# A change to a kernel

A Trainium2 kernel in Tile for eight cores. Each change is traced through the code before it is run; then its result is given, and at the end why.

## The inputs

From the reference program:

~~~python
kernel_name = 'mk_xattn_ffn_d2_seqx_r8_ab98fc'
~~~

The reference program's inputs, by name, type and shape, before any split over the cores:

~~~text
x: bfloat16 [16, 56, 128]
ctx_1024: bfloat16 [16, 1500, 128]
L0_xattn_Wq: bfloat16 [128, 128]
L0_xattn_bq: bfloat16 [128]
L0_xattn_Wk: bfloat16 [128, 128]
L0_xattn_bk: bfloat16 [128]
L0_xattn_Wv: bfloat16 [128, 128]
L0_xattn_bv: bfloat16 [128]
L0_xattn_Wo: bfloat16 [128, 128]
L0_ffn_w_gate: bfloat16 [384, 128]
L0_ffn_w_up: bfloat16 [384, 128]
L0_ffn_w_down: bfloat16 [128, 384]
L1_xattn_Wq: bfloat16 [128, 128]
L1_xattn_Wk: bfloat16 [128, 128]
L1_xattn_Wv: bfloat16 [128, 128]
L1_xattn_gru_wih: bfloat16 [384, 128]
L1_xattn_gru_whh: bfloat16 [384, 128]
L1_xattn_gru_bih: bfloat16 [384]
L1_xattn_gru_bhh: bfloat16 [384]
L1_xattn_slot_norm_w: bfloat16 [128]
L1_xattn_input_norm_w: bfloat16 [128]
L1_ffn_Wg: bfloat16 [8, 128, 512]
L1_ffn_Wu: bfloat16 [8, 128, 512]
L1_ffn_Wd: bfloat16 [8, 512, 128]
~~~

## The kernel

This version passes the check below. Parts that the changes do not touch are left out, as marked.

~~~python
import concourse.bass as bass
import concourse.bass_isa as bass_isa
import concourse.tile as tile
from concourse import mybir
F32 = mybir.dt.float32
BF = mybir.dt.bfloat16
I16 = mybir.dt.int16
U16 = mybir.dt.uint16
I32 = mybir.dt.int32
AX = mybir.AxisListType
OP = mybir.AluOpType
AF = mybir.ActivationFunctionType
ET = mybir.EngineType
GROUPS = [list(range(8))]
B, N, M, D = 2, 56, 1500, 128
NT = B * N
CP, CC = 125, 12
QMAX = 32767.0
S0 = 8 ** -0.5
S1 = 128 ** -0.5
LARGE = 1e28
BOOST = (1.0, 0.0)
QB = 10.0
WARM = 5
FILL = (0.07, 0.15, 8.0)
PEC = (3, 6, 9, 11)
MAGIC, NA, NB = 0x5F376908, 1.5008789, 1.5000006
EPS_HI = 9.98377799987793e-07
EPS_LO = 1e-6 - EPS_HI
ALL8 = ("core_a", "core_b", "hbm")
class Sched:
    LAT = {("V", "V"): 0.13, ("P", "P"): 0.0, ("A", "A"): 0.17, ("G", "G"): 0.1}
    LAT1 = {("V", "V"): 0.18, ("P", "P"): 0.0, ("A", "A"): 0.17, ("G", "G"): 0.1, ("V", "P"): 0.15, ("A", "P"): 0.17, ("A", "V"): 0.15,
            ("V", "A"): 0.14, ("G", "V"): 0.09, ("V", "G"): 0.18}
    def __init__(self, lats=None):
        self.lats = lats or self.LAT
        self.ops, self.wr, self.rd, self.base = [], {}, {}, 0.0
    def op(self, eng, dur, fn, r=(), w=(), t0=0.0, boost=0.0):
        i = len(self.ops)
        deps = set()
        for k in r:
            deps.update(self.wr.get(k, ()))
        for k in w:
            deps.update(self.wr.get(k, ()))
            deps.update(self.rd.get(k, ()))
        for k in w:
            self.wr[k], self.rd[k] = [i], []
        for k in r:
            self.rd.setdefault(k, []).append(i)
        deps.discard(i)
        self.ops.append(dict(e=eng, d=dur, f=fn, deps=deps, t0=t0, boost=boost + self.base))
    def lat(self, a, b):
        return self.lats.get((a["e"], b["e"]), 0.2)
    def run(self, fill=None):
        n = len(self.ops)
        succ = [[] for _ in range(n)]
# ... lines 57 to 66 left out
        for i in avail:
            ready[i] = self.ops[i]["t0"]
        order = []
        while avail:
            best = None
            for i in avail:
                o = self.ops[i]
                st = max(ready[i], free.get(o["e"], 0.0))
                if best is None or st < best:
                    best = st
            engs = {self.ops[i]["e"] for i in avail if max(ready[i], free.get(self.ops[i]["e"], 0.0)) <= best + 1e-9}
# ... lines 78 to 90 left out
            for j in succ[i]:
                left[j] -= 1
                ready[j] = max(ready.get(j, self.ops[j]["t0"]), end + self.lat(o, self.ops[j]))
                if left[j] == 0:
                    avail.append(j)
        order.sort(key=lambda q: (self.ops[q]["st"], q))
        done, out = set(), []
        def put(q):
            if q in done:
                return
            done.add(q)
            for d in sorted(self.ops[q]["deps"]):
                put(d)
            out.append(q)
# ... lines 105 to 107 left out
        for q in out:
            o = self.ops[q]
            if fill is not None and o["e"] == "P":
                at = max(at, fill[3])
                while o["st"] - at > fill[2]:
# ... lines 113 to 118 left out
def dv(n, mode=1.0):
    return 0.062 + n / 960.0 / mode
def ap_(n):
    return 0.051 + n / 1200.0
def as_(n):
    return 0.093 + n / 1200.0
def gp(n):
    return 0.1 + n / 550.0
def mm(n, k=1):
    return 0.06 + k * max(0.05, n / 1400.0)
def input_shard_spec():
    return {
        "x": (ALL8, None, None),
        "ctx_1024": (ALL8, None, None),
        "L0_ffn_w_gate": (ALL8, None),
        "L0_ffn_w_up": (ALL8, None),
        "L0_ffn_w_down": (ALL8, None),
    }
def kernel(tc, ins, outs):
    nc = tc.nc
    vec, act, pool_e, pe, sp = nc.vector, nc.scalar, nc.gpsimd, nc.tensor, nc.sync
    ins = {k: v[tuple(slice(None) for _ in v.shape)] for k, v in ins.items()}
    out = outs[0][:, :, :]
    with tc.sbuf_pool(name="const", bufs=1) as cst:
        act.preload_act_table(AF.Exp)
        x_sb = cst.tile([NT, D], BF, name="x_sb")
        ctx = cst.tile([CP, B, CC, D], BF, name="ctx")
        wsm = cst.tile([128, 7, 128], BF, name="wsm")
        rows = cst.tile([4, 128], BF, name="rows")
# ... lines 148 to 156 left out
        lw = cst.tile([48, 3, 128], BF, name="lw")
# ... lines 158 to 164 left out
        wgru = cst.tile([128, 6, 128], BF, name="wgru")
        sp.dma_start(out=wgru[:, 0:3], in_=ins["L1_xattn_gru_wih"].rearrange("(c p) h -> p c h", p=128))
        sp.dma_start(out=wgru[:, 3:6], in_=ins["L1_xattn_gru_whh"].rearrange("(c p) h -> p c h", p=128))
        brow = cst.tile([6, 128], BF, name="brow")
        sp.dma_start(out=brow[0:3, :], in_=ins["L1_xattn_gru_bih"].rearrange("(c p) -> c p", p=128))
        sp.dma_start(out=brow[3:6, :], in_=ins["L1_xattn_gru_bhh"].rearrange("(c p) -> c p", p=128))
        mg = cst.tile([128, 8, 512], BF, name="mg")
        mu = cst.tile([128, 8, 512], BF, name="mu")
        md = cst.tile([128, 8, 4, 128], BF, name="md")
# ... lines 174 to 178 left out
        def T(shape, dt, name):
            return cst.tile(shape, dt, name=name)
        idb, idf = T([128, 128], BF, "idb"), T([128, 128], F32, "idf")
        m16, hmask = T([128, 16], F32, "m16"), T([128, 8], F32, "hmask")
        mx, warm = T([128, 1], F32, "mx"), T([128, 1], F32, "warm")
        V4L = CC * 128
        v4 = [T([128, 4 * V4L + 32], BF, f"v4_{b}") for b in range(B)]
        onesm, ones = T([128, 160], BF, "onesm"), T([128, 128], BF, "ones")
        ctxT = [T([128, CC, 128], BF, f"ctxT{b}") for b in range(B)]
        kT = T([128, B, CC, 128], BF, "kT")
        cols, wT = T([128, 4], F32, "cols"), T([128, 4, 128], BF, "wT")
        qbd = T([128, B, 8, N], BF, "qbd")
        oT = T([128, NT], BF, "oT")
# ... lines 192 to 200 left out
        def rsqrt(S, v, p, k, r, w, boost=0.0):
            uid[0] += 1
            n = f"rq{uid[0]}"
            ti, y, hw, t = T([p, k], I32, n + "i"), T([p, k], F32, n + "y"), T([p, k], F32, n + "w"), T([p, k], F32, n + "t")
            S.op("V", 0.07, lambda: vec.tensor_scalar(out=ti[:], in0=v.bitcast(I32), scalar1=1, scalar2=None,
                                                      op0=OP.logical_shift_right), r=[r], w=[n + "i"], boost=boost)
            S.op("V", 0.07, lambda: vec.tensor_scalar(out=hw[:], in0=v, scalar1=-0.5, scalar2=None, op0=OP.mult),
                 r=[r], w=[n + "w"], boost=boost)
            S.op("V", 0.07, lambda: vec.tensor_scalar(out=y[:].bitcast(I32), in0=ti[:], scalar1=-1.0, scalar2=float(MAGIC),
                                                      op0=OP.mult, op1=OP.add), r=[n + "i"], w=[n + "y"], boost=boost)
            for j, c in enumerate((NA, NB)):
                if k == 1:
                    S.op("V", 0.07, lambda: vec.scalar_tensor_tensor(out=t[:], in0=y[:], scalar=hw[:, 0:1], in1=y[:],
                                                                     op0=OP.mult, op1=OP.mult),
                         r=[n + "y", n + "w"], w=[n + "t"], boost=boost)
                else:
                    S.op("V", 0.07, lambda: vec.tensor_tensor(out=t[:], in0=y[:], in1=hw[:], op=OP.mult),
                         r=[n + "y", n + "w"], w=[n + "t"], boost=boost)
                    S.op("V", 0.07, lambda: vec.tensor_tensor(out=t[:], in0=t[:], in1=y[:], op=OP.mult),
                         r=[n + "y"], w=[n + "t"], boost=boost)
                S.op("V", 0.07, lambda c=c: vec.scalar_tensor_tensor(out=y[:], in0=t[:], scalar=c, in1=y[:], op0=OP.add,
                                                                     op1=OP.mult),
                     r=[n + "t"], w=[n + "y"] + ([w] if j else []), boost=boost)
            return y
        def center(S, src, dst, r, w, wr, name, both=False):
            k = 2 if both else 1
            st, mv, ve = T([NT, 6], F32, name + "_st"), T([NT, 2], F32, name + "_mv"), T([NT, k], F32, name + "_ve")
            S.op("V", 0.2, lambda: vec.bn_stats(out=st[:], in_=src[:]), r=[r], w=[f"{name}st"])
            S.op("V", 0.075, lambda: vec.bn_aggr(out=mv[:], in_=st[:]), r=[f"{name}st"], w=[f"{name}mv"])
            S.op("V", 0.07, lambda: vec.tensor_scalar(out=ve[:, 0:1], in0=mv[:, 1:2], scalar1=1e-5, scalar2=None, op0=OP.add),
                 r=[f"{name}mv"], w=[name + "vea"])
            if both:
                S.op("V", 0.07, lambda: vec.tensor_scalar(out=ve[:, 1:2], in0=mv[:, 1:2], scalar1=1.0 + 1e-6, scalar2=1e-11,
                                                          op0=OP.mult, op1=OP.add), r=[f"{name}mv"], w=[name + "veb"])
            S.op("V", 0.0, None, r=[name + "vea", name + "veb"], w=[name + "ve"])
            y = rsqrt(S, ve[:], NT, k, name + "ve", wr)
            S.op("V", 0.2, lambda: vec.tensor_scalar(out=dst[:], in0=src[:], scalar1=mv[:, 0:1], scalar2=None,
                                                     op0=OP.subtract), r=[r, f"{name}mv"], w=[w])
            return y
        def cp(eng, out_, in_):
            (act.copy if eng == "A" else vec.tensor_copy)(out_, in_)
        def vmul(out_, in0, s1, s2=None, op0=OP.mult, op1=None):
            if op1 is None:
                vec.tensor_scalar(out=out_, in0=in0, scalar1=s1, scalar2=s2, op0=op0)
            else:
                vec.tensor_scalar(out=out_, in0=in0, scalar1=s1, scalar2=s2, op0=op0, op1=op1)
        with tc.psum_pool(name="psA", bufs=1) as psA:
            SC = [psA.tile([128, 2, 512], F32, name=f"sc{i}", bufs=1) for i in range(3)]
            TR = psA.tile([128, 512], F32, name="tr", bufs=1)
            o_ps = psA.tile([128, 512], F32, name="o", bufs=1)
            S = Sched(Sched.LAT1)
            for k, t0 in (("x", 2.0), ("ctx00", 2.9), ("Wq", 3.2), ("Wk", 3.3), ("ctx01", 5.3), ("Wv", 5.3), ("bq", 4.6),
                          ("ctx1", 5.4), ("lw", 6.2), ("rows", 7.4), ("Wo", 8.0), ("L1w", 8.5), ("gru", 9.0), ("brow", 10.0)):
                S.op("D", 0.0, None, w=[k], t0=t0)
            def mk_id():
                pool_e.memset(idb[:], 1.0)
                pool_e.affine_select(out=idb[:], in_=idb[:], pattern=[[-1, 128]], compare_op=OP.is_equal, fill=0.0,
                                     base=0, channel_multiplier=1)
            S.op("G", 0.4, mk_id, w=["idb"], t0=1.95, boost=50)
            def mk_m16():
                pool_e.memset(m16[:], 1.0)
                pool_e.affine_select(out=m16[:], in_=m16[:], pattern=[[-8, 16]], compare_op=OP.is_ge, fill=0.0,
                                     base=0, channel_multiplier=1)
                pool_e.affine_select(out=m16[:], in_=m16[:], pattern=[[8, 16]], compare_op=OP.is_ge, fill=0.0,
                                     base=7, channel_multiplier=-1)
                pool_e.tensor_tensor(out=hmask[:], in0=m16[:, 0:8], in1=m16[:, 8:16], op=OP.add)
                pool_e.memset(mx[:], 0.0)
                pool_e.tensor_copy(out=idf[:], in_=idb[:])
            S.op("G", 0.9, mk_m16, r=["idb"], w=["m16", "idf", "mx"], boost=40)
            def mk_ones():
                vec.memset(onesm[:], 0.0)
                vec.memset(onesm[:].rearrange("p (j x) -> p j x", x=40)[:, :, 0:8], 1.0)
                vec.memset(ones[:], 1.0)
                vec.memset(dcol[:], 1.0 / D)
                for b in range(B):
                    vec.memset(ctxT[b][:, :, 125:128], 0.0)
                    vec.memset(pnT[b][:, :, 125:128], 0.0)
            S.op("V", 0.4, mk_ones, w=["ones"], boost=50)
            def v4z(eng, b, g):
                eng.memset(v4[b][:, 0:4 * V4L].bitcast(F32).rearrange("p (j x) -> p j x", j=4)[:, :, 256 * g:256 * g + 256], 0.0)
            for g in range(3):
                S.op("G", 0.9, lambda g=g: v4z(pool_e, 0, g), r=["idf"] + ([f"v40{g - 1}m"] if g else []), w=[f"v40{g}m"], boost=30)
            S.op("G", 2.7, lambda: pool_e.memset(v4[1][:].bitcast(F32), 0.0), r=["v402m"], w=["v410m", "v411m", "v412m"])
            def tpose(dst, src, np_, nf, ps, pk, r, w, eng, boost=0.0):
                tv = ps.bitcast(BF)[0:nf, 0:np_]
                S.op("P", mm(np_, 1), lambda: pe.transpose(out=tv, in_=src, identity=idb[0:np_, 0:np_]), r=r + ["idb"], w=[pk],
                     boost=boost)
                S.op(eng, ap_(np_), lambda: cp(eng, dst, tv), r=[pk], w=w, boost=boost)
            def ctx_t(b, lo, n, ps, pk, eng, r, boost=0.0):
                tv = ps.bitcast(BF).rearrange("p (c m) -> p c m", m=128)
                def f():
                    for c in range(n):
                        pe.transpose(out=tv[:, c, 0:CP], in_=ctx[:, b, lo + c, :], identity=idb[0:CP, 0:CP])
                S.op("P", 0.02 + 0.105 * n, f, r=[r, "idb"], w=[pk], boost=boost)
                S.op(eng, 0.093 + 0.104 * n if eng == "A" else 0.08 + 0.065 * n,
                     lambda: cp(eng, ctxT[b][:, lo:lo + n, 0:CP], tv[:, 0:n, 0:CP]), r=[pk, "ones"],
                     w=[f"cT{b}{g}" for g in range(lo // 4, (lo + n) // 4)], boost=boost)
            def k_proj(b, g, ps, pk, eng):
                S.op("P", mm(512), lambda: pe.matmul(ps, lhsT=wT[:, 1, :], rhs=ctxT[b][:, 4 * g:4 * g + 4, :], start=True, stop=True),
                     r=["WkT", f"cT{b}{g}"], w=[pk])
                S.op(eng, 0.48 if eng == "A" else 0.6, lambda: cp(eng, kT[:, b, 4 * g:4 * g + 4, :].rearrange("p c m -> p (c m)"), ps),
                     r=[pk], w=[f"k{b}{g}"])
            def v_proj(b, g, ps, pk, eng):
                dg = v4[b][:].rearrange("p (j x) -> p j x", x=V4L + 8)[:, :, 0:V4L].rearrange("p j (c q) -> p j c q", q=32)
                def f():
                    for c in range(4):
                        pe.matmul(ps[0:CP, 128 * c:128 * c + 128], lhsT=ctxT[b][:, 4 * g + c, 0:CP], rhs=wT[:, 2, :],
                                  start=True, stop=True)
                S.op("P", mm(128, 4), f, r=["WvT", f"cT{b}{g}"], w=[pk])
                S.op(eng, 0.6, lambda: cp(eng, dg[0:CP, :, 16 * g:16 * g + 16, 0:8],
                                          ps[0:CP, :].rearrange("p (c j d) -> p j c d", j=4, d=8)),
                     r=[pk, f"v4{b}{g}m"], w=[f"v{b}{g}"])
            xc, xcT, y0, dg0 = T([NT, D], BF, "xc"), T([128, NT], BF, "xcT"), T([NT, D], BF, "y0"), T([NT, NT], BF, "dg0")
            S.base = QB
            ctx_t(0, 0, 4, SC[0][:, 0], "sc0", "V", "ctx00", 2)
            rs0 = center(S, x_sb, xc, "x", "xc", "rs0", "ln0")
            tpose(wT[:, 0, :], wsm[:, 0, :], 128, 128, SC[1][:, 0], "sc1", ["Wq"], ["WqT"], "A", boost=6)
            tv0 = o_ps[:].bitcast(BF)
            S.op("P", mm(112), lambda: pe.transpose(out=tv0[:, 0:NT], in_=xc[:], identity=idb[0:NT, 0:NT]), r=["xc", "idb"], w=["o"], boost=6)
            S.op("A", ap_(112), lambda: act.copy(xcT[:], tv0[:, 0:NT]), r=["o"], w=["xcT"], boost=6)
            S.op("P", mm(128), lambda: pe.matmul(o_ps[0:NT, 0:128], lhsT=xcT[:], rhs=wT[:, 0, :], start=True, stop=True),
                 r=["xcT", "WqT"], w=["o"], boost=6)
            S.op("A", ap_(128), lambda: act.copy(y0[:], o_ps[0:NT, 0:128]), r=["o"], w=["y0"], boost=6)
            S.op("V", 0.1, lambda: vmul(dg0[:], idb[0:NT, 0:NT], rs0[:, 0:1]), r=["rs0", "idb"], w=["dg0"], boost=6)
            S.op("P", mm(112), lambda: pe.matmul(o_ps[:, 0:NT], lhsT=y0[:], rhs=dg0[:], start=True, stop=True), r=["y0", "dg0"], w=["o"],
                 boost=6)
            S.op("P", 0.05, lambda: pe.transpose(out=SC[0][:, 1].bitcast(BF)[:, 0:1], in_=rows[0:1, :],
                                                 identity=idb[0:1, 0:1]), r=["bq", "idb"], w=["sc0"])
            S.op("V", 0.06, lambda: vec.tensor_copy(out=cols[:, 0:1], in_=SC[0][:, 1].bitcast(BF)[:, 0:1]),
                 r=["sc0"], w=["cols0"])
            def mk_q(b):
                vec.scalar_tensor_tensor(
                    out=qbd[:, b], in0=o_ps[:, b * N:(b + 1) * N].unsqueeze(1).to_broadcast([128, 8, N]),
                    scalar=cols[:, 0:1], in1=hmask[:].unsqueeze(2).to_broadcast([128, 8, N]), op0=OP.add, op1=OP.mult)
            S.op("V", 0.6, lambda: mk_q(0), r=["o", "cols0", "m16"], w=["qbd0"], boost=6)
            S.op("V", 0.6, lambda: mk_q(1), r=["o", "cols0", "m16"], w=["qbd1"], boost=-QB)
            tpose(wT[:, 1, :], wsm[:, 1, :], 128, 128, TR[:], "tr", ["Wk"], ["WkT"], "A", boost=2)
            k_proj(0, 0, SC[1][:, 0], "sc1", "A")
            S.base = 0.0
            ctx_t(0, 4, 8, SC[2][:, 0], "sc2", "V", "ctx01")
            tpose(wT[:, 2, :], wsm[:, 2, :], 128, 128, TR[:], "tr", ["Wv"], ["WvT"], "V")
            S.base = 4.0
            v_proj(0, 0, TR[:], "tr", "V")
            k_proj(0, 1, TR[:], "tr", "V")
            k_proj(0, 2, TR[:], "tr", "V")
            v_proj(0, 1, TR[:], "tr", "V")
            v_proj(0, 2, TR[:], "tr", "V")
            ctx_t(1, 0, 8, TR[:], "tr", "V", "ctx1")
            k_proj(1, 0, TR[:], "tr", "V")
            ctx_t(1, 8, 4, TR[:], "tr", "V", "ctx1")
            k_proj(1, 1, TR[:], "tr", "V")
            v_proj(1, 0, TR[:], "tr", "V")
            k_proj(1, 2, TR[:], "tr", "V")
            v_proj(1, 1, TR[:], "tr", "V")
            v_proj(1, 2, TR[:], "tr", "V")
            S.base = 0.0
            NP = 12
            P_ = [T([CP, 2, 2, 4, N], BF, f"p{i}") for i in range(NP)]
            dsum = [T([CP, 2, 2, 4, N], BF, f"dsum{b}") for b in range(B)]
            rc = T([128, B, N], F32, "rc")
            def col_tiles(lhs, src, lo, start, stop):
                for j in range(4):
                    for g in range(4):
                        pe.matmul(o_ps[32 * g:32 * g + 32, lo:lo + N], lhsT=lhs(j, g), rhs=src[:, g // 2, g % 2, j, :],
                                  start=(start and j == 0), stop=(stop and j == 3),
                                  tile_position=(0, 32 * g), skip_group_check=True)
            one = lambda j, g: onesm[0:CP, 32 * j:32 * j + 32]
            def attend_chunk(i):
                b, c = i // CC, i % CC
                s, p, sk = SC[i % 3], P_[i % NP], [f"sc{i % 3}"]
                pk = f"p{i % NP}"
                def sc_():
                    for r in range(2):
                        rw = slice(64 * r, 64 * r + 64)
                        pe.matmul(s[:, r, 0:448], lhsT=kT[rw, b, c, :], rhs=qbd[rw, b].rearrange("p h n -> p (h n)"),
                                  start=True, stop=True)
                S.op("P", 0.4, sc_, boost=0.5 * (2 * CC - i), r=[f"k{b}{c // 4}", f"qbd{b}"], w=sk)
                S.op("A", 0.8, lambda: act.activation(out=p[:].rearrange("p r g j n -> p r (g j n)"), in_=s[0:CP, :, 0:448],
                                                      func=AF.Exp, scale=S0), r=sk, w=[pk])
                ok = "o"
                S.op("P", 0.25, lambda: col_tiles(
                    lambda j, g: v4[b][0:CP, j * V4L + c * 128 + 32 * g:j * V4L + c * 128 + 32 * g + 32], p, 0, c == 0, c == CC - 1),
                    r=[pk, f"v{b}{c // 4}"], w=[ok])
                fl = "p r g j n -> p (r g j n)"
                if c in PEC:
                    S.op("P", 0.25, lambda: col_tiles(one, p, N, False, c == CC - 1), r=[pk, "ones"] + [f"ds{b}"] * (c == CC - 1), w=[ok])
                elif c >= 1:
                    a_, ak = (P_[(i - 1) % NP], f"p{(i - 1) % NP}") if c == 1 else (dsum[b], f"ds{b}")
                    S.op("V", 0.53, lambda: vec.tensor_tensor(out=dsum[b][:].rearrange(fl), in0=a_[:].rearrange(fl),
                                                              in1=p[:].rearrange(fl), op=OP.add), r=[pk, ak], w=[f"ds{b}"])
                if c == CC - 2:
                    S.op("P", 0.25, lambda: col_tiles(one, dsum[b], N, False, False), r=[f"ds{b}", "ones"], w=[ok])
                if c == CC - 1:
                    S.op("V", 0.42, lambda: vec.reciprocal(out=rc[:, b], in_=o_ps[:, N:2 * N]), r=[ok], w=[f"rc{b}"])
                    S.op("V", 0.13, lambda: vec.tensor_tensor(out=oT[:, b * N:(b + 1) * N], in0=o_ps[:, 0:N], in1=rc[:, b],
                                                              op=OP.mult), r=[ok, f"rc{b}"], w=[f"oT{b}"])
            for i in range(CC):
                attend_chunk(i)
            for i in range(CC, 2 * CC):
                attend_chunk(i)
            for b in range(B):
                S.op("A", 1.4, lambda b=b: act.activation(out=csq[:, b], in_=ctxT[b][:], func=AF.Square), r=[f"p{k}" for k in range(NP)], w=[f"csq{b}"])
            nb = 12
            wv = lw[:].rearrange("p c (k i) -> p (c k) i", i=32)
            am, q0, r_, s_, inv, sh, sl = (T([48, nb], F32, "lq_" + n_) for n_ in ("am", "q0", "r", "s", "inv", "sh", "sl"))
            bc = lambda a_: a_[:].unsqueeze(2).to_broadcast([48, nb, 32])
            lq1, lt1, le1 = T([48, nb, 32], BF, "lq_q1"), T([48, nb, 32], F32, "lq_t1"), T([48, nb, 32], F32, "lq_e1")
            lqi, ldq = T([48, nb, 32], I16, "lq_qi"), T([48, 3, 128], BF, "lq_dq")
            wl = T([128, 3, 48], BF, "wl")
            S.op("V", 0.47, lambda: vec.tensor_reduce(out=am[:], in_=wv, axis=AX.X, op=OP.max, apply_absolute_value=True),
                 r=["lw"], w=["am"], t0=13.0)
            S.op("V", 0.07, lambda: vmul(q0[:], am[:], 1.0 / 7.0), r=["am"], w=["q0"])
            S.op("V", 0.07, lambda: vec.scalar_tensor_tensor(out=r_[:], in0=q0[:], scalar=-8.0, in1=am[:], op0=OP.mult, op1=OP.add),
                 r=["q0", "am"], w=["r_"])
            S.op("V", 0.07, lambda: vec.tensor_tensor(out=r_[:], in0=r_[:], in1=q0[:], op=OP.add), r=["q0"], w=["r_"])
            S.op("V", 0.07, lambda: vec.scalar_tensor_tensor(out=s_[:], in0=r_[:], scalar=1.0 / 7.0, in1=q0[:], op0=OP.mult, op1=OP.add),
                 r=["r_", "q0"], w=["s_"])
            S.op("V", 0.07, lambda: vmul(s_[:], s_[:], 1e-12, op0=OP.max), w=["s_"])
            S.op("V", 0.16, lambda: vec.reciprocal(out=inv[:], in_=s_[:]), r=["s_"], w=["inv"])
            S.op("V", 0.07, lambda: vec.tensor_scalar(out=sh[:].bitcast(I32), in0=s_[:].bitcast(I32), scalar1=-256, scalar2=None,
                                                      op0=OP.bitwise_and), r=["s_"], w=["sh"])
            S.op("V", 0.07, lambda: vec.tensor_tensor(out=sl[:], in0=s_[:], in1=sh[:], op=OP.subtract), r=["sh"], w=["sl"])
            pt = pool_e.tensor_tensor
            def f():
                pt(out=lq1[:], in0=wv, in1=bc(inv), op=OP.mult)
                pt(out=lt1[:], in0=lq1[:], in1=bc(sh), op=OP.mult)
                pt(out=le1[:], in0=wv, in1=lt1[:], op=OP.subtract)
                pt(out=lt1[:], in0=lq1[:], in1=bc(sl), op=OP.mult)
                pt(out=le1[:], in0=le1[:], in1=lt1[:], op=OP.subtract)
                pt(out=le1[:], in0=le1[:], in1=bc(inv), op=OP.mult)
                pt(out=lqi[:], in0=lq1[:], in1=le1[:], op=OP.add)
            S.op("G", 5.6, f, r=["inv", "sl", "sh", "lw"], w=["lqi"])
            S.op("V", 0.2, lambda: vmul(lqi[:], lqi[:], 7.0, -8.0, OP.min, OP.max), w=["lqi"])
            S.op("V", 0.47, lambda: vec.tensor_tensor(out=ldq[:].rearrange("p c (k i) -> p (c k) i", i=32), in0=lqi[:], in1=bc(s_),
                                                      op=OP.mult), r=["lqi", "s_"], w=["ldq"])
            tb = TR[:].bitcast(BF)
            def f():
                for i in range(3):
                    pe.transpose(out=tb[:, i * 48:(i + 1) * 48], in_=ldq[:, i, :], identity=idb[0:48, 0:48])
                pe.transpose(out=tb[:, 160:288], in_=wsm[:, 3, :], identity=idb[:])
                pe.transpose(out=tb[:, 144:148], in_=rows[:], identity=idb[0:4, 0:4])
                pe.transpose(out=tb[:, 148:154], in_=brow[:], identity=idb[0:6, 0:6])
            S.op("P", 0.5, f, r=["ldq", "Wo", "rows", "brow"], w=["tr"], boost=4)
            def f():
                vec.tensor_copy(out=wl[:].rearrange("p c k -> p (c k)"), in_=tb[:, 0:144])
                vec.tensor_copy(out=wT[:, 3, :], in_=tb[:, 160:288])
                vec.tensor_copy(out=cols[:, 1:4], in_=tb[:, 145:148])
                vec.tensor_copy(out=c6[:], in_=tb[:, 148:154])
            S.op("V", 0.5, f, r=["tr"], w=["c6", "cols"], boost=4)
            S.op("V", 0.07, lambda: vec.tensor_tensor(out=gb[:, 0:2], in0=c6[:, 0:2], in1=c6[:, 3:5], op=OP.add), r=["c6"], w=["gba"])
            S.op("V", 0.07, lambda: vmul(gb[:, 0:2], gb[:, 0:2], 0.5), r=["gba"], w=["gbb"])
            S.op("V", 0.07, lambda: vmul(gb[:, 3:4], c6[:, 5:6], 0.5), r=["c6"], w=["gbc"])
            S.op("V", 0.07, lambda: vec.tensor_tensor(out=gb[:, 2:3], in0=c6[:, 2:3], in1=gb[:, 3:4], op=OP.add), r=["gbc"], w=["gbd"])
            S.op("V", 0.14, lambda: vec.tensor_copy(out=sel[:], in_=idf[0:4, 3:4].to_broadcast([4, 128])), r=["idf"], w=["sel"], t0=12.0)
            bvc = T([128, NT], BF, "bvc")
            S.op("V", 0.1, lambda: vec.tensor_copy(out=bvc[:], in_=cols[:, 1:2].to_broadcast([128, NT])), r=["cols"], w=["bvc"])
# ... lines 457 to 467 left out
        ps_cm = tc.psum_pool(name="psB", bufs=1)
        ps = ps_cm.__enter__()
        BK = [ps.tile([128, 512], F32, name=f"bk{i}", bufs=1) for i in range(8)]
        S = Sched()
        x1, xc1, xn1 = T([NT, D], F32, "x1"), T([NT, D], F32, "xc1"), T([NT, D], F32, "xn1")
        ax = T([NT, 1], F32, "ax")
        def amax(S, dst, src, r, w, n):
            S.op("V", dv(n), lambda: vec.tensor_reduce(out=dst[:], in_=src, axis=AX.X, op=OP.max, apply_absolute_value=True), r=r, w=[w])
        def first_norm(S, name):
            def f():
                pe.matmul(BK[0][0:NT, 0:128], lhsT=bvc[:], rhs=wT[:, 3, :], start=True, stop=False)
                pe.matmul(BK[0][0:NT, 0:128], lhsT=oT[:], rhs=wT[:, 3, :], start=False, stop=True)
            S.op("P", mm(128, 2), f, w=["b0"])
            S.op("V", dv(128), lambda: vec.tensor_tensor(out=x1[:], in0=BK[0][0:NT, 0:128], in1=x_sb[:], op=OP.add), r=["b0"], w=["x1"])
            rs1 = center(S, x1, xc1, "x1", "xc1", "rs1", name)
            amax(S, ax, xc1[:], ["xc1"], "ax", 128)
            S.op("V", 0.07, lambda: vec.tensor_tensor(out=mx[0:NT, :], in0=ax[:], in1=rs1[:], op=OP.mult), r=["ax", "rs1"], w=["mx"])
            S.op("V", 0.13, lambda: vmul(xn1[:], xc1[:], rs1[:, 0:1]), r=["rs1", "xc1"], w=["xn1"])
            S.op("P", 0.3, lambda: pe.transpose(out=BK[1][:, 0:NT], in_=xn1[:], identity=idf[0:NT, 0:NT]), r=["xn1"], w=["b1"])
        first_norm(S, "ln1")
        rmx, rmn, okk, flag0 = T([128, 1], F32, "rmx"), T([128, 1], F32, "rmn"), T([128, 1], F32, "okk"), T([1, 1], I32, "flag0")
        onef = T([128, 1], F32, "onef")
        S.op("V", 0.06, lambda: vec.memset(onef[:], 1.0), w=["onef"], boost=3)
        S.op("V", 0.18, lambda: vec.tensor_reduce(out=rmx[:], in_=rc[:], axis=AX.XY, op=OP.max), w=["rmx"], boost=3)
        S.op("V", 0.18, lambda: vec.tensor_reduce(out=rmn[:], in_=rc[:], axis=AX.XY, op=OP.min), w=["rmn"], boost=3)
        S.op("V", 0.07, lambda: vec.tensor_scalar(out=rmx[:], in0=rmx[:], scalar1=LARGE, scalar2=None, op0=OP.is_le), w=["rmx"], boost=3)
        S.op("V", 0.07, lambda: vec.scalar_tensor_tensor(out=okk[:], in0=rmn[:], scalar=1.0 / LARGE, in1=rmx[:], op0=OP.is_ge, op1=OP.mult),
             r=["rmx", "rmn"], w=["okk"], boost=3)
        S.op("P", 0.1, lambda: pe.matmul(BK[2][0:1, 0:1], lhsT=okk[:], rhs=onef[:], start=True, stop=True), r=["okk", "onef"], w=["b2"], boost=3)
        S.op("V", 0.07, lambda: vec.tensor_scalar(out=flag0[:], in0=BK[2][0:1, 0:1], scalar1=127.5, scalar2=None, op0=OP.is_lt), r=["b2"],
             w=["flag0"], boost=3)
# ... lines 499 to 501 left out
        with tc.If(fv > 0):
# ... lines 503 to 552 left out
            S = Sched()
# ... lines 554 to 556 left out
        S = Sched(Sched.LAT1)
# ... lines 558 to 560 left out
            def f():
                pool_e.partition_all_reduce(red[:], src_max, channels=128, reduce_op=bass_isa.ReduceOp.max)
                with tc.collective(replica_groups=GROUPS, shared_outs=[ev[:]], sems=1, stream=name) as cc:
                    (recv,) = cc.sems
                    inc = cc.remote_dma_broadcast_einops(ev[:], red[:], remote_sem=recv, repeat="R p f -> S p R f")
                    cc.wait_inc(recv, inc, acquire=[ev[:]])
            S.op("G", 0.4, f, r=[r], w=[name + "g"])
            S.op("D", 0.3, None, r=[name + "g"], w=[name + "e"])
            S.op("V", 0.08, lambda: vec.tensor_scalar(out=j8[:], in0=ev[:, :, 0], scalar1=1.0 / QMAX, scalar2=1e-12, op0=OP.mult,
                                                      op1=OP.max, accum_out=s[:]), r=[name + "e"], w=[name + "s"])
# ... lines 571 to 579 left out
            def f(k=k, w8=w8):
                wf = w8[:].rearrange("p r f -> p (r f)")
                for c in range(3):
                    pe.matmul(BK[2 + k][:, c * NT:(c + 1) * NT], lhsT=wf[:, 128 * c:128 * c + 128], rhs=xq[:], start=True, stop=True)
            S.op("P", mm(112, 3), f, r=["xq"] + ["mgt"] * k, w=[f"b{2 + k}"])
            if k == 0:
                S.op("V", dv(W3), lambda: vec.tensor_reduce(out=mgt[:], in_=BK[2][:, 0:W3], axis=AX.X, op=OP.max, apply_absolute_value=True),
                     r=["b2"], w=["mgt"])
# ... lines 588 to 597 left out
        S.op("V", 0.48, lambda: vec.scalar_tensor_tensor(out=ga[:], in0=gq[:], scalar=-1.0, in1=gq[:], op0=OP.mult, op1=OP.max), r=["gq"], w=["ga"])
# ... lines 599 to 603 left out
        S.op("V", 0.24, lambda: vec.tensor_tensor(out=sgn[:], in0=sgg[:], in1=sgu[:], op=OP.mult), r=["sgg", "sgu"], w=["sgn"])
        S.op("V", 0.24, lambda: vmul(sgq[:], th[:], 32768.0, 32768.0, OP.mult, OP.add), r=["th"], w=["sgq"])
        S.op("V", 0.48, lambda: vec.tensor_tensor_reduce(out=g2[:], in0=ga[:], in1=sgq[:], scale=sgs[:, 0:1], scalar=0.0, op0=OP.mult,
                                                         op1=OP.max, accum_out=m2[:]), r=["ga", "sgs", "sgq"], w=["g2", "m2"])
        s2, i2 = gscale(m2[:], "g2x", "m2")
        S.op("V", 0.3, lambda: vmul(g2q[:], g2[:], i2[:, 0:1]), r=["g2xi", "g2"], w=["g2q"])
        S.op("V", 0.07, lambda: vec.tensor_tensor(out=c2[:], in0=s2[:], in1=su[:], op=OP.mult), r=["g2xs", "gus"], w=["c2"])
        S.op("V", 0.48, lambda: vec.tensor_tensor_reduce(out=o2[:], in0=g2q[:], in1=ua[:], scale=c2[:, 0:1], scalar=0.0, op0=OP.mult,
                                                         op1=OP.max, accum_out=m3[:]), r=["g2q", "c2", "ua"], w=["o2", "m3"])
        s3, i3 = gscale(m3[:], "g3x", "m3")
        S.op("V", 0.42, lambda: vec.tensor_tensor(out=o2s[:], in0=o2[:], in1=sgn[:], op=OP.mult), r=["o2", "sgn"], w=["o2s"])
# ... lines 615 to 617 left out
        def f():
            for c in range(3):
                pe.matmul(BK[0][0:NT, 0:128], lhsT=od[:, c * NT:(c + 1) * NT], rhs=wd8[:, :, :, c].rearrange("p r o -> p (r o)"),
                          start=(c == 0), stop=(c == 2))
        S.op("P", mm(128, 3), f, r=["od"], w=["b0"])
        S.op("V", dv(128), lambda: vec.tensor_tensor(out=x2[:], in0=BK[0][0:NT, 0:128], in1=x1[:], op=OP.add), r=["b0", "x1"], w=["x2"])
        wk1 = T([128, 128], BF, "wk1")
        PB = BK[4]
        def f():
            for i in range(6):
                pe.transpose(out=PB[:].bitcast(BF)[:, i * 128:(i + 1) * 128], in_=wgru[:, i, :], identity=idb[:])
        S.op("P", mm(128, 6), f, w=["b4"])
        def f():
            tv = PB[:].bitcast(BF)
            act.copy(wgT[:, 0:5].rearrange("p c m -> p (c m)"), tv[:, 0:640])
            act.mul(wgT[:, 5], tv[:, 640:768], 0.5)
        S.op("A", 0.8, f, r=["b4"], w=["wgT"])
        S.op("P", mm(128), lambda: pe.matmul(PB[:, 0:128], lhsT=sel[:], rhs=rows[:], start=True, stop=True), r=["sel"], w=["b4"])
        S.op("V", 0.2, lambda: vec.tensor_tensor(out=wk1[:], in0=wsm[:, 5, :], in1=PB[:, 0:128], op=OP.mult), r=["b4"], w=["wk1"])
# ... lines 637 to 641 left out
        def f():
            for b in range(B):
                for c in range(CC):
                    pe.matmul(BK[7][:, b * CC + c:b * CC + c + 1], lhsT=csq[:, b, c, :], rhs=dcol[:], start=True, stop=True)
        S.op("P", 1.0, f, w=["b7"])
        S.op("V", 0.1, lambda: vec.tensor_scalar(out=cms[:], in0=BK[7][0:CP, 0:B * CC], scalar1=1e-6, scalar2=None, op0=OP.add),
             r=["b7"], w=["cms"])
        crs = rsqrt(S, cms[:], CP, B * CC, "cms", "crs")
        for b in range(B):
# ... lines 651 to 653 left out
            for h in range(2):
                k = 4 + (2 * b + h) % 3
                tv = BK[k][:].bitcast(BF).rearrange("p (c m) -> p c m", m=128)
                def f(b=b, h=h, tv=tv):
                    for c in range(6):
                        pe.transpose(out=tv[:, c, 0:CP], in_=pn[b][:, 6 * h + c, 0:128], identity=idb[0:CP, 0:CP])
# ... lines 660 to 665 left out
        HB = [[T([128, N], BF, f"hb{b}_{i}") for i in range(2)] for b in range(B)]
        HF = [[T([128, N], F32, f"hf{b}_{i}") for i in range(2)] for b in range(B)]
        HL, hqT = T([128, NT], F32, "HL"), T([128, NT], BF, "hqT")
        epsr = T([2, N], BF, "epsr")
        LT = {}
        def L(shape, dt, nm, b):
            if (nm, b) not in LT:
                LT[nm, b] = T(shape, dt, f"{nm}_{b}")
            return LT[nm, b]
        def slot_iter(S, it, b, safe):
# ... lines 676 to 679 left out
            K = lambda n_: f"{n_}_{b}"
# ... lines 681 to 687 left out
                S.op("V", 0.1, lambda: vec.tensor_tensor(out=sq[:], in0=hb[:], in1=hb[:], op=OP.mult), r=[hk], w=[K("sq")])
                S.op("P", 0.03, lambda: pe.matmul(S1_[0:N, 400:401], lhsT=sq[:], rhs=dcol[:], start=True, stop=True), r=[K("sq")], w=[sk[1]],
                     boost=1.0)
                S.op("V", 0.07, lambda: vec.tensor_scalar(out=ms[:], in0=S1_[0:N, 400:401], scalar1=1e-6, scalar2=None, op0=OP.add),
                     r=[sk[1]], w=[K("ms")], boost=1.0)
# ... lines 693 to 699 left out
            E_, A_ = [L([CP, N, 6], BF, f"e{hf}", b) for hf in range(2)], [L([CP, N, 6], BF, f"a{hf}", b) for hf in range(2)]
            su_, ru = su_all[:, it, b, :], L([CP, 12], BF, "ru", b)
            for hf in range(2):
                def f(hf=hf):
                    for c in range(6):
                        pe.matmul(views[hf][:, c, :], lhsT=pnT[b][:, 6 * hf + c, :], rhs=qa[:], start=True, stop=True)
# ... lines 706 to 710 left out
                    def f(sv=sv, mxs=mxs, sbt=sbt, ev=ev):
                        vec.tensor_reduce(out=mxs[:], in_=sv, axis=AX.X, op=OP.max)
                        vec.tensor_tensor(out=sbt[:], in0=sv, in1=mxs[:].unsqueeze(2).to_broadcast([CP, 6, N]), op=OP.subtract)
                        act.activation(out=ev, in_=sbt[:], func=AF.Exp, scale=S1)
# ... lines 715 to 717 left out
                S.op("V", 0.42, lambda hf=hf, ev=ev: vec.tensor_reduce(out=su_[:, 6 * hf:6 * hf + 6], in_=ev, axis=AX.X, op=OP.add),
                     r=[K(f"e{hf}")], w=[f"su{it}{b}{hf}"])
            def f():
                with nc.allow_low_precision("bf16 reciprocal for a bf16 product"):
                    vec.reciprocal(out=ru[:], in_=su_)
            S.op("V", 0.14, f, r=[f"su{it}{b}0", f"su{it}{b}1"], w=[K("ru")])
            for hf in range(2):
                S.op("V", 0.24, lambda hf=hf: vec.tensor_tensor(
                    out=A_[hf][:], in0=E_[hf][:], in1=ru[:, 6 * hf:6 * hf + 6].unsqueeze(1).to_broadcast([CP, N, 6]), op=OP.mult),
                    r=[K("ru"), K(f"e{hf}")], w=[K(f"a{hf}")])
# ... lines 728 to 732 left out
            def f():
                pe.matmul(S0_[:, 400:456], lhsT=ones[0:2, :], rhs=epsr[:], start=True, stop=False)
                for c in range(CC):
                    pe.matmul(S0_[:, 400:456], lhsT=ru[:, c:c + 1].to_broadcast([CP, 128]), rhs=E_[c // 6][:, :, c % 6], start=False,
                              stop=(c == CC - 1))
            S.op("P", 0.5, f, r=[K("ru"), K("e0"), K("e1"), "epsr"], w=[sk[0] + "d"])
            for hf in range(2):
                def f(hf=hf):
                    for c in range(6):
                        pe.matmul(M0[:, 0:N], lhsT=pn[b][:, 6 * hf + c, :], rhs=A_[hf][:, :, c], start=(hf == 0 and c == 0),
                                  stop=(hf == 1 and c == 5))
# ... lines 744 to 746 left out
            S.op("V", 0.13, lambda: vec.tensor_tensor(out=uT[:], in0=M0[:, 0:N], in1=rd[:], op=OP.mult), r=[mk + "u", K("rd")], w=[K("uT")])
            def f():
                for g, (lo, k) in enumerate(((56, 0), (168, 2), (112, 1))):
                    pe.matmul(M0[:, lo:lo + N], lhsT=wgT[:, 3 + k], rhs=hb[:], start=True, stop=False)
                    pe.matmul(M0[:, lo:lo + N], lhsT=wx[:, 128 * k:128 * k + 128], rhs=uT[:], start=False, stop=True)
# ... lines 752 to 758 left out
            S.op("V", 0.13, lambda: vec.tensor_tensor(out=n1[:], in0=tr_[:], in1=hnh[:], op=OP.mult), r=[K("tr_"), K("hnh")], w=[K("n1")])
            S.op("V", 0.13, lambda: vec.tensor_tensor(out=n2[:], in0=M0[:, 168:224], in1=n1[:], op=OP.add), r=[K("n1"), mk + "u"], w=[K("n2")])
# ... lines 761 to 766 left out
            S.op("V", 0.13, lambda: vec.tensor_tensor(out=md_[:], in0=om[:], in1=nn[:], op=OP.mult), r=[K("om"), K("nn")], w=[K("md_")])
            if it == 2:
                S.op("V", 0.13, lambda: vec.tensor_tensor(out=HL[:, b * N:(b + 1) * N], in0=md_[:], in1=zh[:], op=OP.add),
                     r=[K("md_"), K("zh")], w=[f"HL{b}"])
            else:
                S.op("V", 0.13, lambda: vec.tensor_tensor(out=nb_[:], in0=md_[:], in1=zh[:], op=OP.add), r=[K("md_"), K("zh")], w=[nk])
                S.op("G", 0.26, lambda: pool_e.tensor_tensor(out=nf[:], in0=md_[:], in1=zh[:], op=OP.add), r=[K("md_"), K("zh")], w=[nk + "f"])
        def slot_start(S, i=0):
            S.op("P", 0.3, lambda: pe.transpose(out=BK[1][:, 0:NT], in_=h0[:], identity=idf[0:NT, 0:NT]), r=["h0"], w=["b1"])
            for b in range(B):
                S.op("A", 0.1, lambda b=b: act.copy(HB[b][i][:], BK[1][:, b * N:(b + 1) * N]), r=["b1"], w=[f"h{b}{i}"])
                S.op("A", 0.1, lambda b=b: act.copy(HF[b][i][:], BK[1][:, b * N:(b + 1) * N]), r=["b1"], w=[f"h{b}{i}f"])
        def slot_end(S):
            S.op("P", 0.3, lambda: pe.transpose(out=BK[6][0:NT, 0:128], in_=HL[:], identity=idf[:]), r=["HL0", "HL1"], w=["b6x"])
            S.op("V", 0.2, lambda: vec.tensor_tensor(out=x3[:], in0=BK[6][0:NT, 0:128], in1=x2[:], op=OP.add), r=["b6x"], w=["x3"])
# ... lines 782 to 787 left out
        def f():
            vec.memset(mhalf[:], -0.5)
            vec.memset(epsr[:], EPS_LO)
            vec.memset(epsr[0:1, :], EPS_HI)
        S.op("V", 0.3, f, w=["mhalf", "epsr"])
        slot_start(S)
        S.base = 0.0
# ... lines 795 to 798 left out
        S.base = 0.0
        slot_end(S)
        smx, smn, ok1, flag1 = T([CP, 1], F32, "smx"), T([CP, 1], F32, "smn"), T([CP, 1], F32, "ok1"), T([1, 1], I32, "flag1")
        sk = [f"su{it}{b}{hf}" for it in range(3) for b in range(2) for hf in range(2)]
        S.op("V", 0.14, lambda: vec.tensor_reduce(out=smx[:], in_=su_all[:].rearrange("p i b c -> p (i b c)"), axis=AX.X, op=OP.max),
             r=sk, w=["smx"], boost=3)
# ... lines 805 to 817 left out
        with tc.If(fv1 > 0):
            S = Sched()
            slot_start(S, 1)
            S.run()
            with tc.For_i(0, 3, 1):
                S = Sched()
# ... lines 824 to 831 left out
            S = Sched()
            slot_end(S)
            S.run()
        S = Sched()
# ... lines 836 to 849 left out
        SI = [T([128, 4 * NT], F32, f"si{i}") for i in range(3)]
        HH = [T([128, 4, NT], BF, f"hh{i}") for i in range(3)]
# ... lines 852 to 854 left out
                def f(e=e, bk=bk, w_=w_):
                    for c in range(4):
                        pe.matmul(BK[bk][:, c * NT:(c + 1) * NT], lhsT=w_[:, e, 128 * c:128 * c + 128], rhs=x3T[:], start=True, stop=True)
# ... lines 858 to 861 left out
            def f(e=e, j=j):
                for c in range(4):
                    pe.matmul(BK[6][0:NT, 0:128], lhsT=HH[j][:, c, :], rhs=md[:, e, c, :], start=(e == 0 and c == 0), stop=(e == 7 and c == 3))
# ... lines 865 to 877 left out
~~~

## The check

Each version is built for the chip and then run in the instruction-level simulator with its race detector on. The run must end, and the outputs must be finite and agree with the reference within bounds. A version can fail by a data race, a semaphore race, a deadlock, NaN or inf, wrong values, a read of memory that it has not written, or a refusal by the build. The simulator fills memory that was never written with NaN and refuses most reads of bytes that still belong to an earlier tile. Tile gives a tile its slot at its first write; tiles of one tag take their slots in the order in which the code first writes them, while other ready work may be reordered; a deadlock over slots is found when the kernel is built. The race detector takes semaphore waits and drains, with what follows from them, as order. Queue order serves between TensorE's matmuls and transposes, except in the row-tile case below; on another engine it does not order a compute instruction's write after an earlier compute instruction's read, whatever the distance. It also counts as data races, when nothing orders them, two engines on one PSUM bank and 32-partition quadrant, reads included; two matmuls from different row tiles of one tiling mode into one bank and quadrant; and two Pool instructions in which different Q7 cores both read or both write the same 16 partitions, the cores being counted from each operand's start partition. A wait on an engine's compute instruction covers its earlier compute instructions. Most reads of SBUF or PSUM bytes last written under another tensor's name are refused, padding included.

## Change 1, to the kernel above

~~~diff
--- before.py
+++ after.py
@@ -23,6 +23,7 @@
 QB = 10.0
 WARM = 5
 FILL = (0.07, 0.15, 8.0)
+SIDE = (3, 6)
 PEC = (3, 6, 9, 11)
 MAGIC, NA, NB = 0x5F376908, 1.5008789, 1.5000006
 EPS_HI = 9.98377799987793e-07
@@ -286,20 +287,20 @@
                 S.op("P", mm(np_, 1), lambda: pe.transpose(out=tv, in_=src, identity=idb[0:np_, 0:np_]), r=r + ["idb"], w=[pk],
                      boost=boost)
                 S.op(eng, ap_(np_), lambda: cp(eng, dst, tv), r=[pk], w=w, boost=boost)
-            def ctx_t(b, lo, n, ps, pk, eng, r, boost=0.0):
+            def ctx_t(b, lo, n, ps, pk, eng, r, also=None, boost=0.0):
                 tv = ps.bitcast(BF).rearrange("p (c m) -> p c m", m=128)
                 def f():
                     for c in range(n):
                         pe.transpose(out=tv[:, c, 0:CP], in_=ctx[:, b, lo + c, :], identity=idb[0:CP, 0:CP])
-                S.op("P", 0.02 + 0.105 * n, f, r=[r, "idb"], w=[pk], boost=boost)
+                S.op("P", 0.02 + 0.105 * n, f, r=[r, "idb"], w=[pk] + [also] * (also is not None), boost=boost)
                 S.op(eng, 0.093 + 0.104 * n if eng == "A" else 0.08 + 0.065 * n,
-                     lambda: cp(eng, ctxT[b][:, lo:lo + n, 0:CP], tv[:, 0:n, 0:CP]), r=[pk, "ones"],
+                     lambda: cp(eng, ctxT[b][:, lo:lo + n, 0:CP], tv[:, 0:n, 0:CP]), r=[pk, "ones"] + [also] * (also is not None),
                      w=[f"cT{b}{g}" for g in range(lo // 4, (lo + n) // 4)], boost=boost)
-            def k_proj(b, g, ps, pk, eng):
+            def k_proj(b, g, ps, pk, eng, also=None):
                 S.op("P", mm(512), lambda: pe.matmul(ps, lhsT=wT[:, 1, :], rhs=ctxT[b][:, 4 * g:4 * g + 4, :], start=True, stop=True),
-                     r=["WkT", f"cT{b}{g}"], w=[pk])
+                     r=["WkT", f"cT{b}{g}"], w=[pk] + [also] * (also is not None))
                 S.op(eng, 0.48 if eng == "A" else 0.6, lambda: cp(eng, kT[:, b, 4 * g:4 * g + 4, :].rearrange("p c m -> p (c m)"), ps),
-                     r=[pk], w=[f"k{b}{g}"])
+                     r=[pk] + [also] * (also is not None), w=[f"k{b}{g}"])
             def v_proj(b, g, ps, pk, eng):
                 dg = v4[b][:].rearrange("p (j x) -> p j x", x=V4L + 8)[:, :, 0:V4L].rearrange("p j (c q) -> p j c q", q=32)
                 def f():
@@ -312,7 +313,7 @@
                      r=[pk, f"v4{b}{g}m"], w=[f"v{b}{g}"])
             xc, xcT, y0, dg0 = T([NT, D], BF, "xc"), T([128, NT], BF, "xcT"), T([NT, D], BF, "y0"), T([NT, NT], BF, "dg0")
             S.base = QB
-            ctx_t(0, 0, 4, SC[0][:, 0], "sc0", "V", "ctx00", 2)
+            ctx_t(0, 0, 4, SC[0][:, 0], "sc0", "V", "ctx00", boost=2)
             rs0 = center(S, x_sb, xc, "x", "xc", "rs0", "ln0")
             tpose(wT[:, 0, :], wsm[:, 0, :], 128, 128, SC[1][:, 0], "sc1", ["Wq"], ["WqT"], "A", boost=6)
             tv0 = o_ps[:].bitcast(BF)
@@ -339,16 +340,12 @@
             S.base = 0.0
             ctx_t(0, 4, 8, SC[2][:, 0], "sc2", "V", "ctx01")
             tpose(wT[:, 2, :], wsm[:, 2, :], 128, 128, TR[:], "tr", ["Wv"], ["WvT"], "V")
+            v_proj(0, 0, TR[:], "tr", "V")
             S.base = 4.0
-            v_proj(0, 0, TR[:], "tr", "V")
             k_proj(0, 1, TR[:], "tr", "V")
+            v_proj(0, 1, TR[:], "tr", "V")
             k_proj(0, 2, TR[:], "tr", "V")
-            v_proj(0, 1, TR[:], "tr", "V")
             v_proj(0, 2, TR[:], "tr", "V")
-            ctx_t(1, 0, 8, TR[:], "tr", "V", "ctx1")
-            k_proj(1, 0, TR[:], "tr", "V")
-            ctx_t(1, 8, 4, TR[:], "tr", "V", "ctx1")
-            k_proj(1, 1, TR[:], "tr", "V")
             v_proj(1, 0, TR[:], "tr", "V")
             k_proj(1, 2, TR[:], "tr", "V")
             v_proj(1, 1, TR[:], "tr", "V")
@@ -365,37 +362,52 @@
                                   start=(start and j == 0), stop=(stop and j == 3),
                                   tile_position=(0, 32 * g), skip_group_check=True)
             one = lambda j, g: onesm[0:CP, 32 * j:32 * j + 32]
+            ring = [0]
+            def side(k):
+                s, sk = SC[ring[0] % 3], f"sc{ring[0] % 3}"
+                ring[0] += 1
+                S.base = 14.0
+                if k == 0:
+                    ctx_t(1, 0, 8, s[:, 0], sk, "V", "ctx1")
+                    ctx_t(1, 8, 4, s[:, 1], sk + "x", "V", "ctx1", sk)
+                else:
+                    k_proj(1, 0, s[:, 0], sk, "V")
+                    k_proj(1, 1, s[:, 1], sk + "x", "V", sk)
+                S.base = 0.0
             def attend_chunk(i):
                 b, c = i // CC, i % CC
-                s, p, sk = SC[i % 3], P_[i % NP], [f"sc{i % 3}"]
+                s, p, sk = SC[ring[0] % 3], P_[i % NP], [f"sc{ring[0] % 3}"]
+                ring[0] += 1
                 pk = f"p{i % NP}"
                 def sc_():
                     for r in range(2):
                         rw = slice(64 * r, 64 * r + 64)
                         pe.matmul(s[:, r, 0:448], lhsT=kT[rw, b, c, :], rhs=qbd[rw, b].rearrange("p h n -> p (h n)"),
                                   start=True, stop=True)
-                S.op("P", 0.4, sc_, boost=0.5 * (2 * CC - i), r=[f"k{b}{c // 4}", f"qbd{b}"], w=sk)
+                S.op("P", 0.4, sc_, boost=8 + 0.5 * (2 * CC - i), r=[f"k{b}{c // 4}", f"qbd{b}"], w=sk)
                 S.op("A", 0.8, lambda: act.activation(out=p[:].rearrange("p r g j n -> p r (g j n)"), in_=s[0:CP, :, 0:448],
                                                       func=AF.Exp, scale=S0), r=sk, w=[pk])
-                ok = "o"
+                ok, oc = f"o{b}", 2 * N * b
                 S.op("P", 0.25, lambda: col_tiles(
-                    lambda j, g: v4[b][0:CP, j * V4L + c * 128 + 32 * g:j * V4L + c * 128 + 32 * g + 32], p, 0, c == 0, c == CC - 1),
-                    r=[pk, f"v{b}{c // 4}"], w=[ok])
+                    lambda j, g: v4[b][0:CP, j * V4L + c * 128 + 32 * g:j * V4L + c * 128 + 32 * g + 32], p, oc, c == 0, c == CC - 1),
+                    r=[pk, f"v{b}{c // 4}"], w=[ok] + ["o"] * (i == 0))
                 fl = "p r g j n -> p (r g j n)"
                 if c in PEC:
-                    S.op("P", 0.25, lambda: col_tiles(one, p, N, False, c == CC - 1), r=[pk, "ones"] + [f"ds{b}"] * (c == CC - 1), w=[ok])
+                    S.op("P", 0.25, lambda: col_tiles(one, p, oc + N, False, c == CC - 1), r=[pk, "ones"] + [f"ds{b}"] * (c == CC - 1), w=[ok])
                 elif c >= 1:
                     a_, ak = (P_[(i - 1) % NP], f"p{(i - 1) % NP}") if c == 1 else (dsum[b], f"ds{b}")
                     S.op("V", 0.53, lambda: vec.tensor_tensor(out=dsum[b][:].rearrange(fl), in0=a_[:].rearrange(fl),
                                                               in1=p[:].rearrange(fl), op=OP.add), r=[pk, ak], w=[f"ds{b}"])
                 if c == CC - 2:
-                    S.op("P", 0.25, lambda: col_tiles(one, dsum[b], N, False, False), r=[f"ds{b}", "ones"], w=[ok])
+                    S.op("P", 0.25, lambda: col_tiles(one, dsum[b], oc + N, False, False), r=[f"ds{b}", "ones"], w=[ok])
                 if c == CC - 1:
-                    S.op("V", 0.42, lambda: vec.reciprocal(out=rc[:, b], in_=o_ps[:, N:2 * N]), r=[ok], w=[f"rc{b}"])
-                    S.op("V", 0.13, lambda: vec.tensor_tensor(out=oT[:, b * N:(b + 1) * N], in0=o_ps[:, 0:N], in1=rc[:, b],
+                    S.op("V", 0.42, lambda: vec.reciprocal(out=rc[:, b], in_=o_ps[:, oc + N:oc + 2 * N]), r=[ok], w=[f"rc{b}"], boost=10)
+                    S.op("V", 0.13, lambda: vec.tensor_tensor(out=oT[:, b * N:(b + 1) * N], in0=o_ps[:, oc:oc + N], in1=rc[:, b],
                                                               op=OP.mult), r=[ok, f"rc{b}"], w=[f"oT{b}"])
             for i in range(CC):
                 attend_chunk(i)
+                if i in SIDE:
+                    side(SIDE.index(i))
             for i in range(CC, 2 * CC):
                 attend_chunk(i)
             for b in range(B):
@@ -408,7 +420,7 @@
             lqi, ldq = T([48, nb, 32], I16, "lq_qi"), T([48, 3, 128], BF, "lq_dq")
             wl = T([128, 3, 48], BF, "wl")
             S.op("V", 0.47, lambda: vec.tensor_reduce(out=am[:], in_=wv, axis=AX.X, op=OP.max, apply_absolute_value=True),
-                 r=["lw"], w=["am"], t0=13.0)
+                 r=["lw"], w=["am"], t0=15.0)
             S.op("V", 0.07, lambda: vmul(q0[:], am[:], 1.0 / 7.0), r=["am"], w=["q0"])
             S.op("V", 0.07, lambda: vec.scalar_tensor_tensor(out=r_[:], in0=q0[:], scalar=-8.0, in1=am[:], op0=OP.mult, op1=OP.add),
                  r=["q0", "am"], w=["r_"])
~~~

### Trace

1. The hunks in order.
 - `SIDE = (3, 6)`: a new constant, used after chunks 3 and 6.
 - `ctx_t` and `k_proj` gain `also`, a second key that the PE op writes and the copy reads. The data they touch is unchanged: `ctxT`, `kT`, and the PSUM view passed in.
 - The call `ctx_t(0, 0, 4, ..., "ctx00", boost=2)` names its boost.
 - The projection list: `v_proj(0, 0)` runs at base 0, `k_proj(0, 2)` and `v_proj(0, 1)` swap, and four calls for batch 1 are removed: `ctx_t(1, 0, 8)`, `k_proj(1, 0)`, `ctx_t(1, 8, 4)`, `k_proj(1, 1)`.
 - New `ring` and `side(k)`: the four removed calls move into `SC` slots.
 - `attend_chunk`: slot from `ring[0] % 3`; keys `o0`/`o1`; columns `oc = 112 * b` of the `o_ps` bank; boosts.
 - The chunk loop calls `side`. The `lq` start estimate goes from 13.0 to 15.0.

2. The positional argument. The old call passed 2 as `boost` in the place now held by `also`. The diff rewrites that call with `boost=2`. `ctx_t(0, 4, 8, ..., "ctx01")` and `side`'s calls pass `also` as a key or leave it out. This closes by `boost=2`.

3. Ring slots. Chunks 0, 1, 2, 3 take slots 0, 1, 2, 0 and `ring[0]` becomes 4. `side(0)` takes slot 1 with keys `sc1` and `sc1x`. Chunks 4, 5, 6 take 2, 0, 1; `side(1)` takes 2; chunk 7 takes 0; the last, chunk 23, takes (23 + 2) % 3 = 1. In `side(0)` the first transpose writes key `sc1`, the second writes `sc1x` and `sc1`, so the second waits on the first copy, and the next chunk on slot 1 waits through `sc1` on the second copy, which reads `also`. The half bank holds 512 fp32 = 1024 bf16, and 8 blocks of 128 bf16 fill it exactly. No fault here.

4. Does the move of the four calls keep writers ahead of readers? `Sched.op` forms dependences as each op is created: for reads, `deps.update(self.wr.get(k, ()))`. A read key without a writer yet yields no dependence. So creation order matters.

5. Creation order for batch 1 after the change. In the base 4.0 block stand, kept unchanged, `v_proj(1, 0, ...)`, `k_proj(1, 2, ...)`, `v_proj(1, 1, ...)`, and `v_proj(1, 2, ...)`. After them come `attend_chunk(0)` to `attend_chunk(3)`, and only then `side(0)`, which creates `ctx_t(1, 0, 8)` and `ctx_t(1, 8, 4)`. Those are the only printed producers of keys `cT10`, `cT11`, `cT12`.

6. First trip: `v_proj(1, 0)` has `r=["WvT", f"cT{b}{g}"]`, that is `WvT` and `cT10`. `wr` holds no `cT10` at that moment, so its matmul depends on `WvT` and on the `tr` history only. Middle: `k_proj(1, 2)` reads `cT12`, likewise without a writer. Last: `v_proj(1, 2)` reads `cT12`, the same.

7. Could scheduling still put the transposes first, by their base of 14.0? When `side(0)` creates the copy with `w=["cT10", "cT11"]`, `op` runs `deps.update(self.rd.get(k, ()))`, and `rd["cT10"]` already holds the `v_proj(1, 0)` matmul. The copy therefore depends on the reader. `put` emits all `deps` of an op before the op itself, whatever start times `run` assigns (its middle is left out). So the read of `ctxT[1]` precedes its fill in every order that respects these dependences, and Tile sees a read followed by a write. Tile's own tracking follows that emitted order and cannot turn it round.

8. Does something else fill those bytes earlier? `mk_ones` writes `vec.memset(ctxT[b][:, :, 125:128], 0.0)`, three columns of each chunk. `v_proj` reads `lhsT=ctxT[b][:, 4 * g + c, 0:CP]`, columns 0 to 124 of each chunk. No printed line writes them besides the `ctx_t` copy `cp(eng, ctxT[b][:, lo:lo + n, 0:CP], ...)`. `ctxT1` is a tile of a `bufs=1` pool under its own name, so it holds no earlier legitimate data of this run. The read meets bytes that were never written, which the simulator fills with NaN. In the earlier version, `ctx_t(1, 0, 8)` and `ctx_t(1, 8, 4)` were created before these reads; the removal took exactly those dependences away.

9. The result would flow on: `v_proj(1, 0)` copies the product into `v4[1]`, and `k_proj(1, 2)` copies into `kT`, so batch 1's attention would also be NaN. The first event remains the read itself.

10. The shared `o_ps` bank. `c == 0` gives `start=True` at chunk 12 for columns 112 to 167, while `o0` and `o1` are separate keys. The Trainium skill's page on PSUM says a first matmul clears the written-bits of the whole bank over the quadrants it writes, other columns included. If chunk 12's AV is emitted before batch 0's `col_tiles(one, dsum[b], ...)` or chunk 11, those later matmuls overwrite rather than add. Nothing printed orders `o1`'s first write after `o0`'s last. V carries projection copies at base 4 and 14 against `dsum` adds at 0, so a lag is plausible. The selection lines of `run` are left out, so this stays a possible wrong value, not a certain one.

11. Vector reads of `o_ps` for batch 0 beside PE writes for batch 1 share a bank. Both go through one tile, and Tile serializes two engines on one bank of a tensor, so no collision arises. Chunk 0 also writes `"o"`, which holds it behind `mk_q(0)` and `mk_q(1)`; chunk 12 follows through `p0`, which chunk 0's AV reads. Closed.

12. Weighing. The read of `ctxT[1]` before its fill is forced by `Sched`'s own dependences and is met early, on every schedule. The cleared written-bits of step 10 come later and only on some schedules. The forecast is a read of memory never written, with NaN in the outputs as the nearest alternative label.

Verdict before the run: it reads memory that it has not written, or goes out of bounds (chance of passing: 3 in 100).

### Result

The version read memory that it had not written, or went out of bounds.

~~~text
concourse.bass_interp.WorkerFailure: Worker process crashed during simulation: 1 (exit code 1), 2 (exit code 1), 3 (exit code 1), 4 (exit code 1), 5 (exit code 1), 6 (exit code 1), 7 (exit code 1), 8 (exit code 1)
Worker 1 raised RuntimeError: Attempt to read data for sbuf tensor ctxT1_147 (id: 27) accessed memory that's uninitialized
(The other workers' errors are in this exception's `raised`, and on stderr.)
~~~

## Trying a fix

Steps 5 to 8 found this fault: the message's `ctxT1` is `ctxT[1]`, read before its fill because the three `v_proj(1, ...)` calls and `k_proj(1, 2)` are created before `side(0)`. They must follow its `ctx_t` calls. Step 10's lost order is restored by letting chunk 12's AV read `o0`.

~~~diff
--- before.py
+++ after.py
@@ -347,8 +347,4 @@
             k_proj(0, 2, TR[:], "tr", "V")
             v_proj(0, 2, TR[:], "tr", "V")
-            v_proj(1, 0, TR[:], "tr", "V")
-            k_proj(1, 2, TR[:], "tr", "V")
-            v_proj(1, 1, TR[:], "tr", "V")
-            v_proj(1, 2, TR[:], "tr", "V")
             S.base = 0.0
             NP = 12
@@ -371,4 +367,9 @@
                     ctx_t(1, 0, 8, s[:, 0], sk, "V", "ctx1")
                     ctx_t(1, 8, 4, s[:, 1], sk + "x", "V", "ctx1", sk)
+                    S.base = 4.0
+                    v_proj(1, 0, TR[:], "tr", "V")
+                    k_proj(1, 2, TR[:], "tr", "V")
+                    v_proj(1, 1, TR[:], "tr", "V")
+                    v_proj(1, 2, TR[:], "tr", "V")
                 else:
                     k_proj(1, 0, s[:, 0], sk, "V")
@@ -391,5 +392,5 @@
                 S.op("P", 0.25, lambda: col_tiles(
                     lambda j, g: v4[b][0:CP, j * V4L + c * 128 + 32 * g:j * V4L + c * 128 + 32 * g + 32], p, oc, c == 0, c == CC - 1),
-                    r=[pk, f"v{b}{c // 4}"], w=[ok] + ["o"] * (i == 0))
+                    r=[pk, f"v{b}{c // 4}"] + ["o0"] * (i == CC), w=[ok] + ["o"] * (i == 0))
                 fl = "p r g j n -> p (r g j n)"
                 if c in PEC:
~~~

The four calls now find writers for `cT10`, `cT11` and `cT12`, and chunks 12 to 23 still find their `k1` and `v1` writers. Chunk 12's clearing matmul follows batch 0's last matmul, so no partial sum loses its written-bits. No space is added. The main risk is in left-out code: a filler matmul may touch columns 112 to 223 of `o_ps`, which batch 1 now uses. A pass is likely. Chance of passing: 84 in 100.

The patched version was refused by the build.

~~~text
(TensorTensor: I-619)Source Kernel "test_kernel:timed_kernel"File "kernel.py",line 444 [ERROR] [NCC_EBIR028] Integer TensorTensor operation add requires matching dtypes for all operands, got in0=bfloat16 in1=float32 out=int16 - All operands of an integer TensorTensor operation on Pool must have the same dtype. Shift operations are the exception where in1 (shift amount) must be uint32.
~~~

### A second try, on top of the first

The refusal is of the build and names neither `ctxT1` nor the patch: whether the first fault is gone is likely but not shown by this message. NCC_EBIR028 matches the last Pool operation of the `lq` chain, `pt(out=lqi[:], in0=lq1[:], in1=le1[:], op=OP.add)`: `lq1` is BF, `le1` F32, `lqi` I16, exactly the three dtypes printed. Neither change 1 nor the first patch altered that line, and the printed code does not explain why the build refuses it only now. The repair must keep the sum out of an integer-output Pool TensorTensor. The sum can stay in `le1` as fp32, and the Vector clamp that follows can read it and write `lqi`. Clamping to the integers -8 and 7 before rounding gives what rounding first gave. The other printed Pool tensor operations have float outputs.

~~~diff
--- before.py
+++ after.py
@@ -442,7 +442,7 @@
                 pt(out=le1[:], in0=le1[:], in1=lt1[:], op=OP.subtract)
                 pt(out=le1[:], in0=le1[:], in1=bc(inv), op=OP.mult)
-                pt(out=lqi[:], in0=lq1[:], in1=le1[:], op=OP.add)
+                pt(out=le1[:], in0=lq1[:], in1=le1[:], op=OP.add)
             S.op("G", 5.6, f, r=["inv", "sl", "sh", "lw"], w=["lqi"])
-            S.op("V", 0.2, lambda: vmul(lqi[:], lqi[:], 7.0, -8.0, OP.min, OP.max), w=["lqi"])
+            S.op("V", 0.2, lambda: vmul(lqi[:], le1[:], 7.0, -8.0, OP.min, OP.max), w=["lqi"])
             S.op("V", 0.47, lambda: vec.tensor_tensor(out=ldq[:].rearrange("p c (k i) -> p (c k) i", i=32), in0=lqi[:], in1=bc(s_),
                                                       op=OP.mult), r=["lqi", "s_"], w=["ldq"])
~~~

The Pool add becomes bf16 plus fp32 into fp32, a form that `le1` already uses in the same chain. The Vector clamp still follows it through key `lqi` and converts at its output. No tile is added. Risks are a different rounding on conversion, a like refusal in a left-out line, and a fault in the attention that the build refusal has hidden. The two orders mended first should hold, so a pass is more likely than not. Chance of passing: 77 in 100.

The patched version passed the check.

The run confirms the `ctxT[1]` repair and the fp32 sum in `le1` together; no run tested the `o0` read alone, and the patched version was not run on a chip. The patch cures the fault. It gives up any order in which chunk 12's first AV, on the same engine, goes ahead of batch 0's last sums; dropping chunk 12's start instead would rest on left-out lines. The filler risk in the first forecast was a guess at such lines.

## Why change 1 failed

`Sched.op` takes `self.wr.get(k, ())` when an op is created, so a reader created before its writer gets no wait on it. The rule comes from the code. Before the change, both `ctx_t(1, ...)` calls stood ahead of these reads.

A second rule showed in the build: its message requires one dtype for all operands of an integer TensorTensor add on Pool.

A chip would be harmed too: by the code's order the projections would use whatever `ctxT1` held (not run).

The trace in hindsight. The forecast was right, for the real cause. Steps 4 to 7 decided it. Step 3 is false in "The half bank holds 512 fp32": `SC` is `[128, 2, 512]` F32, two banks, and `s[:, 0]` is a whole 2 KiB bank of 512 fp32. Its count of 8 blocks stands.

The result leaves step 10, where chunk 12's start clears written-bits of batch 0, not run; that step partly rested on the left-out selection lines. The patched version lacks that hazard: `["o0"] * (i == CC)` orders chunk 12's first write after chunk 11's last `o0` matmul. Step 9's spread of NaN was not run; the simulator stopped at the read. The build's refusal met the first patch, in a line of the `lq` chain that change 1 left alone. The version before change 1 holds the same line and passed, and nothing printed says why it was refused only then.

To carry over. When a change moves a producer call in a scheduler that records dependences at creation, check that every reader that needs its data is still created after it; a reader created earlier gets no wait on it and even forces the producer behind it.
